# A change to a kernel

A Trainium2 kernel in raw Bass. Each change is traced through the code before it is run; then its result is given, and at the end why.

## The inputs

From the reference program:

~~~python
kernel_name = 'mk_flamingo_gated_d1_seqx_r2_c6c78f'
~~~

The reference program's inputs, by name, type and shape:

~~~text
x: float32 [8, 512, 512]
ctx_1024: float32 [8, 512, 512]
g_xattn: float32 [1]
g_ffn: float32 [1]
L0_xattn_Wq: float32 [512, 512]
L0_xattn_Wk: float32 [512, 512]
L0_xattn_Wv: float32 [512, 512]
L0_xattn_Wo: float32 [512, 512]
L0_xattn_bo: float32 [512]
L0_ffn_gate_w: float32 [512, 8]
L0_ffn_Wu: float32 [8, 512, 128]
L0_ffn_Wv: float32 [8, 512, 128]
L0_ffn_Wo: float32 [8, 128, 512]
~~~

## The kernel

This version passes the check below. Parts that the changes do not touch are left out, as marked.

~~~python
import concourse.bass as bass
from concourse import mybir
from contextlib import ExitStack
F32 = mybir.dt.float32
F16 = mybir.dt.float16
U32 = mybir.dt.uint32
ALU = mybir.AluOpType
ACT = mybir.ActivationFunctionType
AXX = mybir.AxisListType.X
P = 128
XS = 16.0
WS = 256.0
EPS = 1e-5
LN_CHAIN = 6
class Count:
    def __init__(self, value=0):
        self.value = value
    def take(self, n=1):
        now = self.value
        self.value = now + n
        return now
# ... lines 22 to 25 left out
def layernorm_factors(pool, link, stats, work, cst, rs, nb, n):
# ... lines 27 to 32 left out
    pool.tensor_tensor(a, d, d, ALU.mult)
    pool.tensor_scalar(m2, m2, 1.0 / n, EPS, ALU.mult, ALU.add)
    link(pool.tensor_scalar(s, s, -0.5, None, ALU.mult))
    link(pool.tensor_tensor(a, a, quarter, ALU.mult))
    link(pool.tensor_tensor(v, a, m2, ALU.add))
# ... lines 38 to 43 stand in the diff
    names += [(n, g) for g in (-2, -1) for n in "qk"]
    def side(g):
        b, j = divmod(g, 4)
        tiles = (4 * (b + 1) + 2 * (j % 2), 4 * (b + 1) + 2 * (j % 2) + 1)
        if b == B - 1:
            return [], []
        return tuple([("x", t), ("c", t)] if j < 2 else [("v", t)] for t in tiles)
    for g in range(steps):
# ... lines 52 to 56 left out
        if b:
            names.append(("oT", g - 4))
        first, second = side(g)
        names += first
        if j == 1 and b >= 2:
            names.append(("ranks", b - 2))
# ... lines 63 to 74 stand in the diff
    E, _, R = wu.shape
    HD = 64
    KC = D // P
    TT = S // P
    K = 2
# ... lines 80 to 82 left out
    TILES = B * TT
    SC2 = XS * XS
    SHIFT = 44.0
    QS = 1.0 / WS
    UR = 2 * P
    ROWS = B * S
# ... lines 89 to 94 stand in the diff
    PASSES = ((0, 0), (0, 1), (1, 0))
    xt = x.rearrange("b (t p) d -> b t p d", p=P)
    ct = ctx_in.rearrange("b (t p) d -> b t p d", p=P)
    out_t = out.rearrange("b (t p) d -> (b t) p d", p=P)
    out_rows = out.rearrange("b s d -> (b s) d")
    table = nc.dram_tensor("expert_rows", (E * REGION + P, ROW // 2), U32, kind="Internal").ap()
    fw_dram = {n: nc.dram_tensor(f"f{n}_split", (P, 2, E, D), F16, kind="Internal").ap() for n in "uvo"}
    uses = bank_uses(B, TT)
    use = {name: k for k, name in enumerate(uses)}
    hi_uses = {name: k for k, name in enumerate(n for n in uses if n[0] in ("x", "c", "v", "q", "k", "oT"))}
    ctx = ExitStack()
    with ctx:
        sb = lambda name, shape, dt=F32: ctx.enter_context(nc.sbuf_tensor(name, shape, dt))
        ps = lambda name, shape, dt=F32: ctx.enter_context(nc.psum_tensor(name, shape, dt))
        sem = lambda name: ctx.enter_context(nc.semaphore(name))
# ... lines 110 to 120 left out
        xn = sb("xn", [P, 2, D])
# ... lines 122 to 130 left out
        O = [sb(f"O{r}", [P, TT, D]) for r in range(2)]
        oT = (sb("oT_hi", [P, KC, P], F16), sb("oT_lo", [P, KC, P], F16))
        second = sb("second_norm", [P, RING * ROW + 4 * D + 2 * D + 4 * D], F16)
        at = Count()
        take = lambda n: second[:, at.take(n):at.value]
# ... lines 136 to 176 left out
        pos_st = sb("pos_staged", [P, 2, TK], U32)
        base = sb("base", [P, E])
        out_rank = sb("outsider_rank", [P, 2, K, E])
        out_pos = sb("outsider_places", [P, K, E], U32)
# ... lines 181 to 201 stand in the diff
        xg_words = xg.rearrange("p r k c -> p (r k) c").bitcast(U32).rearrange("p (r k) c -> p r k c", k=K)
        xg_head = xg[:, :, :, 0:HEAD].rearrange("p r k c -> p (r k) c").bitcast(F32)
        uT = heads[:, XG * K * ROW:XG * K * ROW + 8 * D].rearrange("p (r a n) -> p r a n", r=2, a=2)
# ... lines 205 to 223 left out
        prefix_st = sem("zero_rows_stored")
# ... lines 225 to 235 left out
        evacuated = sem("general_bank_evacuated")
# ... lines 237 to 241 left out
        st_filled = sem("scores_filled")
# ... lines 243 to 250 left out
        x2_st = [sem(f"x2_stored{k}") for k in range(2)]
# ... lines 252 to 264 left out
        outsider_st = sem("outsider_numbers_stored")
        pos_ready = sem("places_ready")
        scattered = [[sem(f"rows_scattered{r}{h}") for h in range(2)] for r in range(2)]
        fw_ld = [sem(f"f_weights_loaded{k}") for k in range(3)]
        fw_hi = sem("f_weight_hi_written")
# ... lines 270 to 277 stand in the diff
        w_sel = sem("unit_scales_ready")
        ids_ready = sem("unit_row_numbers_ready")
# ... lines 280 to 283 left out
        added = [sem(f"results_added{r}") for r in range(2)]
        QK_DMAS = 12
        STEPS = B * 4
# ... lines 287 to 298 left out
        def _(sp):
# ... lines 300 to 302 left out
            def arrange(g):
                s, _ = slot_and_use(g + 2)
                for n, (one, two) in (("q", (Q1, Q2)), ("k", (K1, K2))):
                    sp.wait_ge(evacuated, use[n, g] + 1)
# ... lines 307 to 313 left out
            def max_rows(g):
                s, _ = slot_and_use(g)
# ... lines 316 to 319 left out
            def load_residual(n):
                k = n % 2
                since(sp, x2_st[k], n // 2 * 16)
                since(sp, xn2_ready, 2 * (n - 1))
                sp.dma_start(X2[:, k, :], xt[n // TT, n % TT]).then_inc(x2_ld[k], 16)
            def store_x2(n):
                k = n % 2
                sp.wait_ge(evacuated, use["out", n] + 1)
                sp.dma_start(out_t[n], X2[:, k, :]).then_inc(x2_st[k], 16)
            def turn(n):
                k = n % 2
                sp.wait_ge(row_split, n + 1)
                if n >= 2:
                    sp.wait_ge(filled, use["logits", n - 2] + 1)
                for a in range(2):
                    sp.dma_start_transpose(x2T[:, k, a], row_part(n, a)).then_inc(x2_turned[k], 16)
# ... lines 336 to 370 left out
            def step(b, j):
# ... lines 372 to 397 left out
                if g == STEPS - 6:
                    sp.wait_ge(filled, use["k", g - 1] + 1)
                    sp.wait_ge(filled, use["c", TILES - 1] + 1)
# ... lines 401 to 405 left out
                if g == STEPS - 2:
                    sp.wait_ge(filled, use["k", STEPS - 3] + 1)
                    load_split("o")
# ... lines 409 to 439 stand in the diff
            links, holds = Count(0), Count(0)
            def link(ins):
                ins.then_inc(pool_chain, 1)
                pool.wait_ge(pool_chain, links.take() + 1)
            def hold():
                since(pool, held, holds.value)
                nc.gpsimd.tensor_tensor(junk[:], C["ones32"][:, 0:1], C["ones32"][:, 0:1], ALU.mult).then_inc(held, 1)
                holds.take()
            def factors(b):
                pool.wait_ge(stats_ready, (b + 1) * TT)
                layernorm_factors(nc.gpsimd, link, stats, work, C["ln"], rs[:], nb[:], D).then_inc(ln_ready, 1)
            def factors2(n):
                k = n % 2
                pool.wait_ge(x2_stat, n + 1)
                v, y, r_, b_ = (ln2[:, k, i:i + 1] for i in range(4))
                link(nc.gpsimd.tensor_scalar(v, mv[:, k, 1:2], EPS, None, ALU.add))
                link(nc.gpsimd.tensor_tensor(y, v, C["ln"][:, 1, 0:1], ALU.pow))
                link(nc.gpsimd.tensor_scalar(r_, y, XS, None, ALU.mult))
                nc.gpsimd.tensor_scalar(b_, mv[:, k, 0:1], r_, -1.0, ALU.mult, ALU.mult).then_inc(ln2_ready, 1)
            def add_bias(n):
                k = n % 2
                pool.wait_ge(x2_ld[k], (n // 2 + 1) * 16)
                nc.gpsimd.tensor_tensor(X2[:, k, :], X2[:, k, :], tgbo[:], ALU.add).then_inc(xb_ready, 1)
            def row_lo(n):
                pool.wait_ge(xn2_ready, 2 * n + 2)
                nc.gpsimd.tensor_tensor(row_part(n, 1), xn2, row_part(n, 0), ALU.subtract).then_inc(row_split, 1)
            def scatter(w, h):
                pool.wait_ge(pos_ready, w + 1)
                hold()
                for t in (2 * h, 2 * h + 1):
                    for k in range(K):
                        c = t * K + k
                        nc.gpsimd.indirect_dma_start(table, bass.IndirectOffsetOnAxis(pos_st[:, w % 2, c:c + 1], 0),
                                                     row_words[:, (TT * w + t) % RING, :], None) \
                            .then_inc(scattered[w % 2][h], 16)
# ... lines 475 to 490 left out
            nc.gpsimd.tensor_scalar(tgbo[:], tgbo[:], gate[:, 1:2], None, ALU.mult).then_inc(tgbo_ready, 1)
            pool.wait_ge(tgbo_ready, 1)
            pool.wait_ge(prefix_st, 16)
            def step(b, j):
# ... lines 495 to 499 left out
                for hh in range(2):
                    hd = b * HB + 2 * j + hh
                    for c in (2, 3):
                        pool.wait_ge(ph_ready, hd * 4 + c + 1)
                        nc.gpsimd.tensor_tensor(Pl[:, hh, c, :], P32[:, c, :], Ph[:, hh, c, :],
                                                ALU.subtract).then_inc(pl_pool, 1)
# ... lines 506 to 512 left out
                if j == 3 and b < B - 2:
                    factors(b + 2)
# ... lines 515 to 546 stand in the diff
                return G[:, use[name] % 2, :]
            def hi_part(name, dst, scale):
                act.wait_ge(filled, use[name] + 1)
                src = bank(name)
                if dst.shape[-1] != S:
                    src = src.rearrange("p (c n) -> p c n", c=dst.shape[1])
                nc.scalar.activation(dst, src, ACT.Copy, scale=scale).then_inc(hi_done, 1)
# ... lines 554 to 560 left out
            def exps(hd, hh, *which):
                for c in which:
                    act.wait_ge(st_filled, hd * 4 + c + 1)
# ... lines 564 to 582 left out
            def project_hi(n, g):
                if g > -2:
                    s, turn = slot_and_use(g + 1)
                    act.wait_ge(qk_dma[s], turn * QK_DMAS * 16)
                hi_part((n, g), native[n][0][:], QS)
            def normalise2(n):
                k = n % 2
                act.wait_ge(ln2_ready, n + 1)
                since(act, row_split, n)
                factor = dict(scale=ln2[:, k, 2:3], bias=ln2[:, k, 3:4])
                nc.scalar.activation(xn2, X2[:, k, :], ACT.Identity, **factor).then_inc(xn2_ready, 1)
                if n >= RING:
                    act.wait_ge(*scatters_of(n - RING))
                nc.scalar.activation(row_part(n, 0), X2[:, k, :], ACT.Identity, **factor).then_inc(xn2_ready, 1)
            def gap_exp(w):
                act.wait_ge(gap_ready, w + 1)
                nc.scalar.activation(gexp[:], gap[:], ACT.Exp).then_inc(exp_ready, 1)
# ... lines 600 to 652 left out
                if more:
                    side(ahead + 1)
# ... lines 655 to 667 stand in the diff
            def results(s):
                r = s % 2
                act.wait_ge(w_sel, s + 1)
                since(act, added[r], (s // 2 - 1) * 2 * 16)
                for k in range(K):
                    act.wait_ge(y_filled, s * K + k + 1)
                    nc.scalar.activation(y_sb[:, s % YR, k, :], Y[r][k], ACT.Identity,
# ... lines 675 to 680 stand in the diff
                    unit_hi(s + 1)
                act.wait_ge(s_done, s + 1)
                since(act, y_filled, (s - 1) * K)
                nc.scalar.activation(sT[0][:, s % 2 * UR:(s % 2 + 1) * UR], s32, ACT.Copy).then_inc(s_hi, 1)
# ... lines 685 to 688 left out
        def _(dve):
            links = Count(0)
            def link(ins):
                ins.then_inc(chain, 1)
                dve.wait_ge(chain, links.take() + 1)
            def bank(name):
                return G[:, use[name] % 2, :]
            def lo_part(name, dst, hi_view, scale):
                dve.wait_ge(hi_done, hi_uses[name] + 1)
                src = bank(name)
                if dst.shape[-1] != S:
                    src = src.rearrange("p (c n) -> p c n", c=dst.shape[1])
                nc.vector.scalar_tensor_tensor(out=dst, in0=src, scalar=scale, in1=hi_view,
                                               op0=ALU.mult, op1=ALU.subtract).then_inc(evacuated, 1)
# ... lines 703 to 741 left out
            def x2_rows(n):
                k = n % 2
                dve.wait_ge(filled, use["out", n] + 1)
                dve.wait_ge(xb_ready, n + 1)
                nc.vector.scalar_tensor_tensor(out=X2[:, k, :], in0=bank(("out", n)), scalar=gate[:, 2:3],
                                               in1=X2[:, k, :], op0=ALU.mult, op1=ALU.add).then_inc(evacuated, 1)
                dve.wait_ge(evacuated, use["out", n] + 1)
                link(nc.vector.bn_stats(row_stats[:], X2[:, k, :]))
                since(dve, ln2_ready, n - 1)
                nc.vector.bn_aggr(mv[:, k, :], row_stats[:]).then_inc(x2_stat, 1)
# ... lines 752 to 762 left out
            def take_logits(n):
                dve.wait_ge(filled, use["logits", n] + 1)
                nc.vector.tensor_scalar(lg[:, n % TT, :], bank(("logits", n))[:, 0:E], 1.0 / (XS * WS), None,
                                        ALU.mult).then_inc(evacuated, 1)
            def best_two(w):
# ... lines 768 to 783 left out
            def take_ranks(w):
                dve.wait_ge(filled, use["ranks", w] + 1)
                nc.vector.tensor_copy(rk[:].rearrange("p t e -> p (t e)"), bank(("ranks", w))[:, 0:(TT + 1) * E]) \
                    .then_inc(evacuated, 1)
            def places(w):
                dve.wait_ge(exp_ready, w + 1)
                link(nc.vector.tensor_scalar(den[:], gexp[:], 1.0, None, ALU.add))
                first, other = (w12[:, :, k:k + 1].rearrange("p t o -> p (t o)") for k in range(K))
                link(nc.vector.reciprocal(first, den[:]))
                dve.wait_ge(evacuated, use["ranks", w] + 1)
# ... lines 794 to 806 left out
                if w >= 2:
                    for h in range(2):
                        dve.wait_ge(scattered[w % 2][h], w // 2 * 2 * K * 16)
                nc.vector.tensor_copy(pos_st[:, w % 2], pos_f[:]).then_inc(pos_ready, 1)
            def outsiders():
                number = C["tokid"][:, 0:K].unsqueeze(2).to_broadcast([P, K, E])
                spare_place = C["spare_place"][:].rearrange("p (t e) -> p t e", e=E)
                list_row = C["start"][:].unsqueeze(1).to_broadcast([P, K, E])
                before, good = out_rank[:, 0], out_rank[:, 1]
                nc.vector.tensor_copy(out_head[:, :, 0:1].rearrange("p t o -> p (t o)"), C["tokid"][:, 0:K])
                link(nc.vector.tensor_tensor(before, rk[:, 0:K, :], number, ALU.subtract))
                nc.vector.tensor_scalar(good, both[:, 0:K, :], 1.0, None, ALU.is_lt)
                link(nc.vector.tensor_tensor(before, before, list_row, ALU.add))
                link(nc.vector.tensor_scalar(before, before, -1.0, float(ROW // 8), ALU.add, ALU.mult))
# ... lines 821 to 873 stand in the diff
                turned_lo(n)
                weight_lo("qkvo"[n], n)
# ... lines 876 to 879 left out
            nc.vector.tensor_scalar(gate[:, 2:3], gate[:, 1:2], 1.0 / (XS * WS), None, ALU.mult).then_inc(gate_ready, 1)
            dve.wait_ge(tanh2_done, 1)
            nc.vector.tensor_scalar(gate2[:, 2:3], gate2[:, 1:2], 1.0 / (XS * WS), None, ALU.mult).then_inc(gate_ready, 1)
            nc.vector.tensor_copy(base[:], C["start"][:]).then_inc(gate_ready, 1)
# ... lines 884 to 886 left out
            nc.vector.scalar_tensor_tensor(out=Wg[1][:], in0=g_stage[:], scalar=WS, in1=Wg[0][:], op0=ALU.mult,
                                           op1=ALU.subtract).then_inc(gw_ready, 1)
# ... lines 889 to 899 left out
            dve.wait_ge(prefix_st, 16)
            def step(b, j):
# ... lines 902 to 955 left out
                    side(ahead + 1)
                if j == 1 and b >= 2:
# ... lines 958 to 977 stand in the diff
            def unit_weights(s):
# ... lines 979 to 995 stand in the diff
                if s < UNITS - 1:
                    unit_lo(s + 1)
                dve.wait_ge(a_done, s + 1)
                dve.wait_ge(v_filled, s + 1)
                nc.vector.scalar_tensor_tensor(out=s32, in0=th, scalar=XS * 0.5 / (XS * WS) ** 2,
                                               in1=Vp, op0=ALU.mult, op1=ALU.mult).then_inc(s_done, 1)
                dve.wait_ge(s_hi, s + 1)
                half = slice(s % 2 * UR, (s % 2 + 1) * UR)
                nc.vector.tensor_tensor(sT[1][:, half], s32, sT[0][:, half], ALU.subtract).then_inc(s_lo, 1)
                if s < UNITS - 1:
# ... lines 1006 to 1014 stand in the diff
                for n in range(n0, n1):
                    a, m = parts[n]
# ... lines 1017 to 1020 left out
            def transposes(name, src):
                g = bank(name)
                for c in range(KC):
                    last = nc.tensor.transpose(g[:, c * P:(c + 1) * P], src[:, c * P:(c + 1) * P], C["ident"][:])
                last.then_inc(filled, 1)
# ... lines 1026 to 1039 left out
            def row_max_scores(g, k):
                s, turn = slot_and_use(g)
# ... lines 1042 to 1080 left out
            def out_project(n):
                g = bank(("out", n))
                pe.wait_ge(evacuated, use["oT", n] + 1)
                product(g, split_parts(lambda a, c: oT[a][:, c, :],
                                       lambda m, c: W["o"][m][:, c, :])).then_inc(filled, 1)
            def logits(n):
                g = bank(("logits", n))
                k = n % 2
                pe.wait_ge(x2_turned[k], (n // 2 + 1) * 32)
                parts = [(x2T[:, k, a, c, :], Wg[m][:, c, :]) for c in range(KC) for a, m in PASSES + ((1, 1),)]
                product(g[:, 0:E], parts).then_inc(filled, 1)
            def ranks(w):
                g = bank(("ranks", w))
                pe.wait_ge(both_ready, w + 1)
                for t in range(TT + 1):
                    for k in range(min(t + 1, TT)):
                        last = nc.tensor.matmul(g[:, t * E:(t + 1) * E], C["tri"][:] if k == t else C["ones"][:],
                                                both[:, k, :], start=k == 0, stop=k == min(t, TT - 1))
                last.then_inc(filled, 1)
# ... lines 1100 to 1169 left out
            for b in range(B):
                for j in range(4):
                    step(b, j)
# ... lines 1173 to 1188 stand in the diff
                        for k in range(K):
                            last = nc.tensor.transpose(turned_f[a][:, c * UR + k * P:c * UR + (k + 1) * P],
                                                       xg[:, r, k, HEAD + a * D + c * P:HEAD + a * D + (c + 1) * P], C["ident16"][:])
                    last.then_inc(m_filled, 1)
            def up(n, dst, e, s, done):
# ... lines 1194 to 1198 left out
                last.then_inc(done, 1)
            def down(s, e):
                pe.wait_ge(s_lo, s + 1)
                r = s % 2
                for t in range(K):
                    since(pe, y_taken, (s - 2) * K + t + 1)
                    for a, m in PASSES:
                        w = FW["o"][m][:, bass.ds(e, 1), :].rearrange("p o n -> p (o n)")
                        last = nc.tensor.matmul(Y[r][t], sT[a][:, (r * K + t) * P:(r * K + t + 1) * P], w,
# ... lines 1208 to 1221 stand in the diff
                up("u", U, e, s, u_filled)
                if s < UNITS - 1:
                    unit_transposes(s + 1)
                since(pe, s_done, s)
                up("v", Vp, e, s, v_filled)
# ... lines 1227 to 1232 stand in the diff
def program(nc, x, ctx_1024, g_xattn, g_ffn, wq, wk, wv, wo, bo, gate_w, wu, wvf, wof, out):
    B, S, D = x.shape
    E = wu.shape[0]
    TT, UR, ROWS = S // P, 2 * P, B * S
    UNITS = ROWS * 2 // UR + E - 1
    with ExitStack() as ctx:
        sb = lambda name, shape, dt=F32: ctx.enter_context(nc.sbuf_tensor(name, shape, dt))
        written = ctx.enter_context(nc.semaphore("constants_written"))
        C = {"ident": sb("identity", [P, P]), "ident16": sb("identity16", [P, P], F16),
             "tri": sb("tri", [P, P], F16), "ones": sb("ones", [P, P], F16),
             "ones32": sb("ones32", [P, 1]), "ln": sb("ln_constants", [P, len(LN_CONSTANTS), TT]),
             "iota": sb("expert_numbers", [P, E]), "start": sb("list_starts", [P, E]),
             "thr": sb("block_starts", [P, ROWS // UR]), "unit_no": sb("unit_numbers", [P, UNITS]),
             "tokid": sb("token_numbers", [P, B * TT]), "row_no": sb("window_row_numbers", [P, 2]),
             "spare_place": sb("spare_places", [P, 2 * E]),
             "need": sb("adds_before", [P, UNITS + 1])}
        with nc.sbuf_tensor("wide_ones", [P, P], F32) as wide, nc.sbuf_tensor("above", [P, P], F32) as above, \
                nc.Block() as block:
            @block.vector
            def _(dve):
# ... lines 1253 to 1259 left out
            def _(pool):
                iota = lambda z, step, first, per_row: nc.gpsimd.iota(
# ... lines 1262 to 1283 left out
def kernel(**inputs):
# ... lines 1285 to 1290 left out
    for name in _INS:
        a = _np.ascontiguousarray(inputs[name])
        arrays[f"in_{name}_dram"] = a
        args.append(nc.dram_tensor(f"in_{name}_dram", a.shape, _mybir.dt.from_np(a.dtype), kind="ExternalInput").ap())
# ... lines 1295 to 1298 left out
~~~

## The check

Each version is built for the chip and then run in the instruction-level simulator with its race detector on. The run must end, and the outputs must be finite and agree with the reference within bounds. A version can fail by a data race, a semaphore race, a deadlock, NaN or inf, wrong values, a read of memory that it has not written, or a refusal by the build. The simulator fills memory that was never written with NaN and refuses most reads of bytes that still belong to an earlier tile. The race detector takes semaphore waits and drains, with what follows from them, as order. Queue order serves between TensorE's matmuls and transposes, except in the row-tile case below; on another engine it does not order a compute instruction's write after an earlier compute instruction's read, whatever the distance. It also counts as data races, when nothing orders them, two engines on one PSUM bank and 32-partition quadrant, reads included; two matmuls from different row tiles of one tiling mode into one bank and quadrant; and two Pool instructions in which different Q7 cores both read or both write the same 16 partitions, the cores being counted from each operand's start partition. A wait on an engine's compute instruction covers its earlier compute instructions. Most reads of SBUF or PSUM bytes last written under another tensor's name are refused, padding included.

## Change 1, to the kernel above

~~~diff
--- before.py
+++ after.py
@@ -38,6 +38,18 @@
     link(pool.tensor_tensor(y, v, neg_half, ALU.pow))
     link(pool.tensor_tensor(rs, y, scale, ALU.mult))
     return pool.tensor_tensor(nb, s, rs, ALU.mult)
+GAPS = 8
+def tail_uses(v, first):
+    names = []
+    if 1 <= v <= 4:
+        names.append(("out", first + v - 1))
+    if v <= 3:
+        names.append(("oT", first + v))
+    if v in (0, 1, 3, 4, 5, 6):
+        names.append(("logits", first - 2 + v if v < 2 else first - 3 + v))
+    if v in (2, 7):
+        names.append(("ranks", first // 4 - (v == 2)))
+    return names
 def bank_uses(B, TT):
     steps = 4 * B
     names = [(n, t) for t in range(TT) for n in "xc"] + [("v", t) for t in range(TT)]
@@ -63,12 +75,8 @@
         if b:
             names.append(("out", g - 4))
         names += second
-    for g in range(steps, steps + 6):
-        if g < steps + 4:
-            names += [("oT", g - 4), ("out", g - 4)]
-        names.append(("logits", g - 6))
-        if g % 4 == 1:
-            names.append(("ranks", g // 4 - 2))
+    for v in range(GAPS):
+        names += tail_uses(v, steps - 4)
     return names
 def layer(nc, x, ctx_in, g1, wq, wk, wv, wo, bo, g2, gate_w, wu, wvf, wof, out, C):
     B, S, D = x.shape
@@ -89,6 +97,9 @@
     REGION = UR + ROWS
     BE = ROWS // UR
     UNITS = ROWS * K // UR + E - 1
+    EARLY_BATCHES = B - 2
+    EARLY = -(-(EARLY_BATCHES * S * K - E * (UR - 1)) // UR)
+    LATE = UNITS - EARLY
     HEAD = 8
     ROW = HEAD + 2 * D
     RING, XG, YR = 6, 3, 4
@@ -181,21 +192,36 @@
         out_head = sb("outsider_heads", [P, K, 4])
         junk = sb("junk", [P, 1])
         nt = sb("nt", [P, 2, E])
-        cum = sb("cum", [P, 4, E])
+        cum = sb("cum", [P, 5, E])
         wsel = sb("unit_weights", [P, 4, K])
         wu_s = sb("unit_scales", [P, 2, K])
         spare_h = Ph[:].rearrange("p h t s -> p (h t s)").bitcast(F32)
         at = Count()
         take = lambda n: spare_h[:, at.take(n):at.value]
-        ue, unit_expert, unit_off, need = (take(UNITS) if k == 0 else take(UNITS).bitcast(U32) for k in range(4))
-        uw = take(7 * UNITS).rearrange("p (k u) -> p k u", k=7)
-        ids = take(K * UNITS).bitcast(U32).rearrange("p (u k) -> p u k", k=K)
-        valid = take(K * UNITS).rearrange("p (u k) -> p u k", k=K)
+        l_ue, l_expert, l_off, l_need = (take(LATE) if k == 0 else take(LATE).bitcast(U32) for k in range(4))
+        uw = take(8 * LATE).rearrange("p (k u) -> p k u", k=8)
+        l_ids = take(K * LATE).bitcast(U32).rearrange("p (u k) -> p u k", k=K)
+        valid = take(K * LATE).rearrange("p (u k) -> p u k", k=K)
+        spare_n = xn[:].rearrange("p k d -> p (k d)")
+        at = Count()
+        take = lambda n: spare_n[:, at.take(n):at.value]
+        e_ue, e_expert, e_off, e_need = (take(EARLY) if k == 0 else take(EARLY).bitcast(U32) for k in range(4))
+        e_uw = take(3 * EARLY).rearrange("p (k u) -> p k u", k=3)
+        e_ids = take(K * EARLY).bitcast(U32).rearrange("p (u k) -> p u k", k=K)
+        e_cmp = take(E * BE).rearrange("p (e b) -> p e b", e=E)
+        e_ucmp, e_ucmp2 = (take(EARLY * E).rearrange("p (u e) -> p u e", e=E) for _ in range(2))
+        e_cum = take(4 * E).rearrange("p (k e) -> p k e", k=4)
+        e_up_to = take(E)
+        used = take(E)
+        def listed(early, late, s):
+            return early[:, s:s + 1] if s < EARLY else late[:, s - EARLY:s - EARLY + 1]
+        def ids_of(s):
+            return e_ids[:, s, :] if s < EARLY else l_ids[:, s - EARLY, :]
         p32 = P32[:].rearrange("p t s -> p (t s)")
         cmp = p32[:, 0:E * BE].rearrange("p (e b) -> p e b", e=E)
-        ucmp = p32[:, E * BE:E * BE + UNITS * E].rearrange("p (u e) -> p u e", e=E)
-        ucmp2 = p32[:, E * BE + UNITS * E:E * BE + 2 * UNITS * E].rearrange("p (u e) -> p u e", e=E)
-        spare = p32[:, E * BE + 2 * UNITS * E:4 * S]
+        ucmp = p32[:, E * BE:E * BE + LATE * E].rearrange("p (u e) -> p u e", e=E)
+        ucmp2 = p32[:, E * BE + LATE * E:E * BE + 2 * LATE * E].rearrange("p (u e) -> p u e", e=E)
+        spare = p32[:, E * BE + 2 * LATE * E:4 * S]
         th, s32 = spare[:, 0:UR], spare[:, UR:2 * UR]
         sT = [spare[:, (2 + a) * UR:(3 + a) * UR].bitcast(F16) for a in range(2)]
         xg = heads[:, 0:XG * K * ROW].rearrange("p (r k c) -> p r k c", r=XG, k=K)
@@ -270,8 +296,8 @@
         fw_lo = sem("f_weight_lo_written")
         fw_st = [sem(f"f_weights_stored{k}") for k in range(3)]
         fw_back = {n: sem(f"f{n}_split_loaded") for n in "uvo"}
+        early_ready = sem("early_table_ready")
         table_ready = sem("unit_table_ready")
-        need_ready = sem("needed_adds_ready")
         rows_ld = [sem(f"unit_rows_loaded{r}") for r in range(XG)]
         m_filled = sem("unit_rows_turned")
         t_hi, t_lo = sem("unit_hi_written"), sem("unit_lo_written")
@@ -409,31 +435,44 @@
             for b in range(B):
                 for j in range(4):
                     step(b, j)
-            for g in range(STEPS, STEPS + 5):
-                if g < STEPS + 4:
-                    load_residual(g - 4)
-                turn(g - 5)
-                if g < STEPS + 4:
-                    store_x2(g - 4)
-            sp.wait_ge(table_ready, 2)
-            sp.wait_ge(outsider_st, E * K * 16)
-            sp.wait_ge(prefix_st, 16)
-            for r in range(2):
-                for h in range(2):
-                    sp.wait_ge(scattered[r][h], B // 2 * 2 * K * 16)
             def unit_rows(s):
                 r = s % XG
                 if s >= XG:
                     sp.wait_ge(m_filled, 2 * (s - XG) + 2)
                     sp.wait_ge(w_sel, s - XG + 1)
                     sp.wait_ge(ids_ready, s - XG + 1)
-                first = sp.value_load(unit_off[0:1, s:s + 1], min_val=0, max_val=E * REGION - UR)
+                first = sp.value_load(listed(e_off, l_off, s)[0:1], min_val=0, max_val=E * REGION - UR)
                 sp.dma_start(xg_words[:, r], table[bass.ds(first, UR), :].rearrange("(p k) c -> p k c", k=K)) \
                     .then_inc(rows_ld[r], 16)
+            def between(v):
+                n = TILES - TT + v
+                if v == 0:
+                    turn(n - 1)
+                if v < 4:
+                    load_residual(n)
+                if 1 <= v <= 4:
+                    store_x2(n - 1)
+                if 2 <= v <= 5:
+                    turn(n - 2)
+            sp.wait_ge(early_ready, 3)
+            sp.wait_ge(st_filled, STEPS * 8)
+            for r in range(2):
+                for h in range(2):
+                    sp.wait_ge(scattered[r][h], EARLY_BATCHES // 2 * 2 * K * 16)
+            for s in range(XG):
+                unit_rows(s)
             for s in range(UNITS):
-                unit_rows(s)
+                if s < GAPS:
+                    between(s)
+                if s + XG == EARLY:
+                    sp.wait_ge(table_ready, 3)
+                    sp.wait_ge(outsider_st, E * K * 16)
+                    for r in range(2):
+                        for h in range(2):
+                            sp.wait_ge(scattered[r][h], B // 2 * 2 * K * 16)
+                if s + XG < UNITS:
+                    unit_rows(s + XG)
             for r in range(2):
-                sp.wait_ge(x2_st[r], TILES // 2 * 16)
                 sp.wait_ge(added[r], (UNITS + 1 - r) // 2 * 2 * 16)
         @block.gpsimd
         def _(pool):
@@ -515,32 +554,45 @@
             for b in range(B):
                 for j in range(4):
                     step(b, j)
-            for g in range(STEPS, STEPS + 7):
-                if g < STEPS + 5:
-                    factors2(g - 5)
-                if g < STEPS + 4:
-                    add_bias(g - 4)
-                if g < STEPS + 5:
-                    row_lo(g - 5)
-                if g % 4 == 2:
-                    scatter(g // 4 - 2, 0)
-                    scatter(g // 4 - 2, 1)
-            for r in range(2):
-                pool.wait_ge(x2_st[r], TILES // 2 * 16)
-            pool.wait_ge(need_ready, 1)
-            def unit(s):
+            def between(v):
+                n = TILES - TT + v
+                if v == 0:
+                    factors2(n - 1)
+                if v < 4:
+                    add_bias(n)
+                if v == 0:
+                    row_lo(n - 1)
+                if 2 <= v <= 5:
+                    factors2(n - 2)
+                    row_lo(n - 2)
+                if v in (3, 8):
+                    scatter(B - 2 + v // 8, 0)
+                    scatter(B - 2 + v // 8, 1)
+            def unit_add(s):
                 pool.wait_ge(ids_ready, s + 1)
-                if s:
+                if s in (0, EARLY):
+                    for r in range(2):
+                        pool.wait_ge(x2_st[r], (EARLY_BATCHES * TT if s == 0 else TILES) // 2 * 16)
+                if s and (s < 3 or s == EARLY):
                     pool.wait_ge(added[(s - 1) % 2], ((s - 1) // 2 + 1) * 2 * 16)
+                elif s:
+                    wanted = pool.value_load(listed(e_need, l_need, s)[0:1], min_val=2 * 16, max_val=32 * UNITS)
+                    pool.wait_ge(added[(s - 1) % 2], wanted)
                 hold()
                 pool.wait_ge(y_taken, K * (s + 1))
                 since(pool, added[s % 2], s // 2 * 2 * 16)
                 for k in range(K):
-                    nc.gpsimd.indirect_dma_start(out_rows, bass.IndirectOffsetOnAxis(ids[:, s, k:k + 1], 0),
+                    nc.gpsimd.indirect_dma_start(out_rows, bass.IndirectOffsetOnAxis(ids_of(s)[:, k:k + 1], 0),
                                                  y_sb[:, s % YR, k, :], None, compute_op=ALU.add) \
                         .then_inc(added[s % 2], 16)
-            for s in range(UNITS):
-                unit(s)
+            pool.wait_ge(early_ready, 3)
+            for v in range(UNITS + 1):
+                if v <= GAPS:
+                    between(v)
+                if v == EARLY:
+                    pool.wait_ge(table_ready, 3)
+                if v:
+                    unit_add(v - 1)
         @block.scalar
         def _(act):
             def bank(name):
@@ -655,13 +707,16 @@
             for b in range(B):
                 for j in range(4):
                     step(b, j)
-            for g in range(STEPS, STEPS + 6):
-                if g < STEPS + 4:
-                    hi_part(("oT", g - 4), oT[0][:], 1.0)
-                if g < STEPS + 5:
-                    normalise2(g - 5)
-                if g % 4 == 1:
-                    gap_exp(g // 4 - 2)
+            def between(v):
+                n = TILES - TT + v
+                if v < 4:
+                    hi_part(("oT", n), oT[0][:], 1.0)
+                if v == 0:
+                    normalise2(n - 1)
+                if 2 <= v <= 5:
+                    normalise2(n - 2)
+                if v in (1, 6):
+                    gap_exp(B - 2 + v // 6)
             def unit_hi(s):
                 act.wait_ge(m_filled, 2 * s + 1)
                 nc.scalar.activation(uT[:, s % 2, 0, :], turned_f[0], ACT.Copy).then_inc(t_hi, 1)
@@ -675,6 +730,8 @@
                                          scale=wu_s[:, r, k:k + 1]).then_inc(y_taken, 1)
             unit_hi(0)
             for s in range(UNITS):
+                if s < GAPS:
+                    between(s)
                 act.wait_ge(u_filled, s + 1)
                 nc.scalar.activation(th, U, ACT.Tanh, scale=0.5 / (XS * WS)).then_inc(tanh_ready, 1)
                 if s < UNITS - 1:
@@ -821,53 +878,88 @@
                 link(nc.vector.tensor_tensor(before, before, spare_place, ALU.subtract))
                 link(nc.vector.tensor_tensor(before, before, good, ALU.mult))
                 nc.vector.tensor_tensor(out_pos[:], before, spare_place, ALU.add).then_inc(outsider_ready, 1)
+            def running_sum(z):
+                for k, d in enumerate((1, 2, 4)):
+                    nc.vector.tensor_copy(z[:, k + 1, 0:d], z[:, k, 0:d])
+                    link(nc.vector.tensor_tensor(z[:, k + 1, d:E], z[:, k, d:E], z[:, k, 0:E - d], ALU.add))
             def unit_table():
-                spread_e = lambda z: z.unsqueeze(1).to_broadcast([P, UNITS, E])
-                spread_u = lambda z: z.unsqueeze(2).to_broadcast([P, UNITS, E])
-                before, block_, limit, off, over, blocks, flag = (uw[:, k, :] for k in range(7))
+                spread_e = lambda z: z.unsqueeze(1).to_broadcast([P, LATE, E])
+                spread_u = lambda z: z.unsqueeze(2).to_broadcast([P, LATE, E])
+                number = C["unit_no"][:, 0:LATE]
+                first_, block_, limit, off, over, blocks, flag, done = (uw[:, k, :] for k in range(8))
                 link(nc.vector.tensor_tensor(nt[:, 0, :], base[:], C["start"][:], ALU.subtract))
                 nc.vector.tensor_scalar(nt[:, 1, :], nt[:, 0, :], float(-UR), None, ALU.add)
                 link(nc.vector.tensor_tensor(cmp, nt[:, 0, :].unsqueeze(2).to_broadcast([P, E, BE]),
                                              C["thr"][:].unsqueeze(1).to_broadcast([P, E, BE]), ALU.is_gt))
-                link(nc.vector.tensor_reduce(cum[:, 0, :], cmp, AXX, ALU.add))
-                for k, d in enumerate((1, 2, 4)):
-                    nc.vector.tensor_copy(cum[:, k + 1, 0:d], cum[:, k, 0:d])
-                    link(nc.vector.tensor_tensor(cum[:, k + 1, d:E], cum[:, k, d:E], cum[:, k, 0:E - d], ALU.add))
-                link(nc.vector.tensor_tensor(ucmp, spread_e(cum[:, 3, :]), spread_u(C["unit_no"][:]), ALU.is_le))
+                link(nc.vector.tensor_reduce(cum[:, 4, :], cmp, AXX, ALU.add))
+                link(nc.vector.tensor_tensor(cum[:, 0, :], cum[:, 4, :], used, ALU.subtract))
+                running_sum(cum)
+                link(nc.vector.tensor_tensor(ucmp, spread_e(cum[:, 3, :]), spread_u(number), ALU.is_le))
                 nc.vector.tensor_reduce(limit, ucmp, AXX, ALU.add)
                 link(nc.vector.tensor_tensor(ucmp2, ucmp, spread_e(cum[:, 0, :]), ALU.mult))
-                link(nc.vector.tensor_reduce(before, ucmp2, AXX, ALU.add))
-                nc.vector.tensor_scalar(ue, limit, float(E - 1), None, ALU.min)
-                link(nc.vector.tensor_tensor(block_, C["unit_no"][:], before, ALU.subtract))
-                nc.vector.tensor_copy(unit_expert, ue).then_inc(table_ready, 1)
-                nc.vector.tensor_tensor(over, limit, ue, ALU.subtract)
-                link(nc.vector.tensor_tensor(ucmp, spread_e(C["iota"][:]), spread_u(ue), ALU.is_equal))
+                link(nc.vector.tensor_reduce(first_, ucmp2, AXX, ALU.add))
+                nc.vector.tensor_scalar(l_ue, limit, float(E - 1), None, ALU.min)
+                link(nc.vector.tensor_tensor(block_, number, first_, ALU.subtract))
+                nc.vector.tensor_copy(l_expert, l_ue).then_inc(table_ready, 1)
+                nc.vector.tensor_tensor(over, limit, l_ue, ALU.subtract)
+                link(nc.vector.tensor_tensor(ucmp, spread_e(C["iota"][:]), spread_u(l_ue), ALU.is_equal))
                 nc.vector.tensor_scalar(flag, block_, 0.0, None, ALU.is_equal)
                 link(nc.vector.tensor_tensor(ucmp2, ucmp, spread_e(cum[:, 0, :]), ALU.mult))
                 link(nc.vector.tensor_reduce(blocks, ucmp2, AXX, ALU.add))
+                link(nc.vector.tensor_tensor(ucmp2, ucmp, spread_e(used), ALU.mult))
+                nc.vector.tensor_reduce(done, ucmp2, AXX, ALU.add)
+                link(nc.vector.tensor_tensor(blocks, blocks, flag, ALU.mult))
                 nc.vector.tensor_tensor(ucmp, ucmp, spread_e(nt[:, 1, :]), ALU.mult)
-                link(nc.vector.tensor_tensor(blocks, blocks, flag, ALU.mult))
+                link(nc.vector.tensor_tensor(block_, block_, blocks, ALU.add))
                 nc.vector.tensor_reduce(limit, ucmp, AXX, ALU.add)
-                link(nc.vector.tensor_tensor(block_, block_, blocks, ALU.add))
+                link(nc.vector.tensor_tensor(block_, block_, done, ALU.add))
                 link(nc.vector.tensor_scalar(block_, block_, -1.0, float(UR), ALU.add, ALU.mult))
                 link(nc.vector.tensor_tensor(limit, limit, block_, ALU.min))
-                link(nc.vector.scalar_tensor_tensor(out=off, in0=ue, scalar=float(REGION), in1=limit,
+                link(nc.vector.scalar_tensor_tensor(out=off, in0=l_ue, scalar=float(REGION), in1=limit,
                                                     op0=ALU.mult, op1=ALU.add))
-                nc.vector.tensor_scalar(unit_off, off, float(UR), None, ALU.add).then_inc(table_ready, 1)
+                nc.vector.tensor_scalar(l_off, off, float(UR), None, ALU.add).then_inc(table_ready, 1)
                 nc.vector.tensor_tensor(block_, block_, limit, ALU.subtract)
-                step_ = flag[:, 0:UNITS - 1]
-                link(nc.vector.tensor_tensor(step_, off[:, 1:UNITS], off[:, 0:UNITS - 1], ALU.subtract))
+                step_ = flag[:, 0:LATE - 1]
+                link(nc.vector.tensor_tensor(step_, off[:, 1:LATE], off[:, 0:LATE - 1], ALU.subtract))
                 link(nc.vector.scalar_tensor_tensor(out=block_, in0=over, scalar=float(ROWS), in1=block_,
                                                     op0=ALU.mult, op1=ALU.add))
-                nc.vector.tensor_tensor(valid, C["row_no"][:].unsqueeze(1).to_broadcast([P, UNITS, K]),
-                                        block_.unsqueeze(2).to_broadcast([P, UNITS, K]), ALU.is_ge)
-                link(nc.vector.tensor_tensor(before[:, 0:UNITS - 1], ue[:, 1:UNITS], ue[:, 0:UNITS - 1], ALU.not_equal))
-                link(nc.vector.tensor_scalar(blocks[:, 0:UNITS - 1], step_, float(-UR), None, ALU.is_gt))
-                link(nc.vector.scalar_tensor_tensor(out=step_, in0=step_, scalar=float(UR), in1=blocks[:, 0:UNITS - 1],
+                nc.vector.tensor_tensor(valid, C["row_no"][:].unsqueeze(1).to_broadcast([P, LATE, K]),
+                                        block_.unsqueeze(2).to_broadcast([P, LATE, K]), ALU.is_ge)
+                link(nc.vector.tensor_tensor(first_[:, 0:LATE - 1], l_ue[:, 1:LATE], l_ue[:, 0:LATE - 1], ALU.not_equal))
+                link(nc.vector.tensor_scalar(blocks[:, 0:LATE - 1], step_, float(-UR), None, ALU.is_gt))
+                link(nc.vector.scalar_tensor_tensor(out=step_, in0=step_, scalar=float(UR), in1=blocks[:, 0:LATE - 1],
                                                     op0=ALU.is_lt, op1=ALU.mult))
-                link(nc.vector.tensor_tensor(step_, step_, before[:, 0:UNITS - 1], ALU.max))
-                nc.vector.scalar_tensor_tensor(out=need[:, 1:UNITS], in0=step_, scalar=32.0, in1=C["need"][:, 0:UNITS - 1],
-                                               op0=ALU.mult, op1=ALU.add).then_inc(need_ready, 1)
+                link(nc.vector.tensor_tensor(step_, step_, first_[:, 0:LATE - 1], ALU.max))
+                nc.vector.scalar_tensor_tensor(out=l_need[:, 1:LATE], in0=step_, scalar=32.0,
+                                               in1=C["need"][:, EARLY:UNITS - 1],
+                                               op0=ALU.mult, op1=ALU.add).then_inc(table_ready, 1)
+            def early_table():
+                spread_e = lambda z: z.unsqueeze(1).to_broadcast([P, EARLY, E])
+                spread_u = lambda z: z.unsqueeze(2).to_broadcast([P, EARLY, E])
+                number = C["unit_no"][:, 0:EARLY]
+                first_, block_, other = (e_uw[:, k, :] for k in range(3))
+                link(nc.vector.tensor_tensor(nt[:, 0, :], base[:], C["start"][:], ALU.subtract))
+                link(nc.vector.tensor_scalar(nt[:, 0, :], nt[:, 0, :], float(-UR), None, ALU.add))
+                link(nc.vector.tensor_tensor(e_cmp, nt[:, 0, :].unsqueeze(2).to_broadcast([P, E, BE]),
+                                             C["thr"][:].unsqueeze(1).to_broadcast([P, E, BE]), ALU.is_ge))
+                link(nc.vector.tensor_reduce(e_cum[:, 0, :], e_cmp, AXX, ALU.add))
+                running_sum(e_cum)
+                nc.vector.tensor_scalar(e_up_to, e_cum[:, 3, :], float(EARLY), None, ALU.min)
+                link(nc.vector.tensor_tensor(e_ucmp, spread_e(e_cum[:, 3, :]), spread_u(number), ALU.is_le))
+                nc.vector.tensor_copy(used[:, 0:1], e_up_to[:, 0:1])
+                nc.vector.tensor_tensor(used[:, 1:E], e_up_to[:, 1:E], e_up_to[:, 0:E - 1], ALU.subtract)
+                nc.vector.tensor_reduce(e_ue, e_ucmp, AXX, ALU.add)
+                link(nc.vector.tensor_tensor(e_ucmp2, e_ucmp, spread_e(e_cum[:, 0, :]), ALU.mult))
+                link(nc.vector.tensor_reduce(first_, e_ucmp2, AXX, ALU.add))
+                nc.vector.tensor_copy(e_expert, e_ue).then_inc(early_ready, 1)
+                nc.vector.tensor_tensor(other[:, 0:EARLY - 1], e_ue[:, 1:EARLY], e_ue[:, 0:EARLY - 1], ALU.not_equal)
+                link(nc.vector.tensor_tensor(block_, number, first_, ALU.subtract))
+                link(nc.vector.tensor_scalar(block_, block_, 1.0, float(UR), ALU.add, ALU.mult))
+                nc.vector.scalar_tensor_tensor(out=e_off, in0=e_ue, scalar=float(REGION), in1=block_,
+                                               op0=ALU.mult, op1=ALU.add).then_inc(early_ready, 1)
+                nc.vector.scalar_tensor_tensor(out=e_need[:, 1:EARLY], in0=other[:, 0:EARLY - 1], scalar=32.0,
+                                               in1=C["need"][:, 0:EARLY - 1],
+                                               op0=ALU.mult, op1=ALU.add).then_inc(early_ready, 1)
             for n in range(TT):
                 statistics(n)
             for n in range(TT):
@@ -958,20 +1050,27 @@
                     places(b - 2)
                 if g == 9:
                     outsiders()
+                if g == STEPS - 2:
+                    early_table()
             for b in range(B):
                 for j in range(4):
                     step(b, j)
             head_out(B * HB - 1, (B - 1) % 2)
-            for g in range(STEPS, STEPS + 6):
-                if g < STEPS + 4:
-                    lo_part(("oT", g - 4), oT[1][:], oT[0][:], 1.0)
-                    x2_rows(g - 4)
-                take_logits(g - 6)
-                if g % 4 == 1:
-                    best_two(g // 4 - 2)
-                    take_ranks(g // 4 - 2)
-                    places(g // 4 - 2)
-            unit_table()
+            def between(v):
+                n = TILES - TT + v
+                if 1 <= v <= 4:
+                    x2_rows(n - 1)
+                if v < 4:
+                    lo_part(("oT", n), oT[1][:], oT[0][:], 1.0)
+                if v in (0, 1, 3, 4, 5, 6):
+                    take_logits(n - 2 if v < 2 else n - 3)
+                if v in (1, 6):
+                    best_two(B - 2 + v // 6)
+                if v in (2, 7):
+                    take_ranks(B - 2 + v // 7)
+                    places(B - 2 + v // 7)
+                if v == 7:
+                    unit_table()
             def unit_lo(s):
                 dve.wait_ge(m_filled, 2 * s + 2)
                 nc.vector.tensor_copy(uT[:, s % 2, 1, :], turned_f[1]).then_inc(t_lo, 1)
@@ -979,17 +1078,25 @@
                 r = s % XG
                 column = lambda i: xg_head[:, r * K:(r + 1) * K, i:i + 1].rearrange("p k o -> p (k o)")
                 dve.wait_ge(rows_ld[r], (s // XG + 1) * 16)
-                nc.vector.tensor_copy(ids[:, s, :], column(0)).then_inc(ids_ready, 1)
-                nc.vector.scalar_tensor_tensor(out=wsel[:, 0, :], in0=column(3), scalar=ue[:, s:s + 1], in1=column(1),
+                nc.vector.tensor_copy(ids_of(s), column(0)).then_inc(ids_ready, 1)
+                expert = listed(e_ue, l_ue, s)
+                nc.vector.scalar_tensor_tensor(out=wsel[:, 0, :], in0=column(3), scalar=expert, in1=column(1),
                                                op0=ALU.is_equal, op1=ALU.mult)
-                link(nc.vector.scalar_tensor_tensor(out=wsel[:, 1, :], in0=column(3), scalar=ue[:, s:s + 1], in1=column(2),
+                link(nc.vector.scalar_tensor_tensor(out=wsel[:, 1, :], in0=column(3), scalar=expert, in1=column(2),
                                                     op0=ALU.not_equal, op1=ALU.mult))
-                link(nc.vector.tensor_tensor(wsel[:, 2, :], wsel[:, 0, :], wsel[:, 1, :], ALU.add))
+                if s >= EARLY:
+                    link(nc.vector.tensor_tensor(wsel[:, 2, :], wsel[:, 0, :], wsel[:, 1, :], ALU.add))
                 since(dve, y_taken, (s - 1) * K)
-                nc.vector.tensor_tensor(wu_s[:, s % 2, :], wsel[:, 2, :], valid[:, s, :], ALU.mult).then_inc(w_sel, 1)
+                if s < EARLY:
+                    nc.vector.tensor_tensor(wu_s[:, s % 2, :], wsel[:, 0, :], wsel[:, 1, :], ALU.add).then_inc(w_sel, 1)
+                else:
+                    nc.vector.tensor_tensor(wu_s[:, s % 2, :], wsel[:, 2, :], valid[:, s - EARLY, :],
+                                            ALU.mult).then_inc(w_sel, 1)
             unit_lo(0)
             unit_weights(0)
             for s in range(UNITS):
+                if s < GAPS:
+                    between(s)
                 dve.wait_ge(tanh_ready, s + 1)
                 nc.vector.scalar_tensor_tensor(out=th, in0=th, scalar=1.0, in1=U,
                                                op0=ALU.add, op1=ALU.mult).then_inc(a_done, 1)
@@ -1006,9 +1113,12 @@
                     unit_weights(s + 1)
         @block.tensor
         def _(pe):
+            units_turned = Count(0)
             def bank(name):
                 u = use[name]
                 since(pe, evacuated, u - 1)
+                if units_turned.value:
+                    pe.wait_ge(t_lo if u % 2 else t_hi, units_turned.value)
                 return G[:, u % 2, :]
             def product(out_, parts, n0=0, n1=None):
                 n1 = len(parts) if n1 is None else n1
@@ -1173,16 +1283,23 @@
             for t in range(TT):
                 weighted(B * HB - 1, t)
             pe.wait_ge(o_ready, B * HB)
-            for g in range(STEPS, STEPS + 6):
-                if g < STEPS + 4:
-                    transposes(("oT", g - 4), O[(B - 1) % 2][:, g - STEPS, :])
-                    out_project(g - 4)
-                logits(g - 6)
-                if g % 4 == 1:
-                    ranks(g // 4 - 2)
+            def between(v):
+                for name in tail_uses(v, TILES - TT):
+                    what, n = name
+                    if what == "out":
+                        out_project(n)
+                    elif what == "oT":
+                        transposes(name, O[(B - 1) % 2][:, v, :])
+                    elif what == "logits":
+                        logits(n)
+                    else:
+                        ranks(n)
             def unit_transposes(s):
                 r = s % XG
+                units_turned.take()
                 pe.wait_ge(rows_ld[r], (s // XG + 1) * 16)
+                pe.wait_ge(evacuated, use["oT", TILES - TT] if s == 0 else 1 + max(
+                    use[name] for v in range(min(s, GAPS)) for name in tail_uses(v, TILES - TT)))
                 for a, taken in ((0, t_hi), (1, t_lo)):
                     since(pe, taken, s)
                     for c in range(KC):
@@ -1208,14 +1325,15 @@
                                                 start=(a, m) == PASSES[0], stop=(a, m) == PASSES[-1])
                     last.then_inc(y_filled, 1)
             def expert_of(s):
-                return pe.value_load(unit_expert[0:1, s:s + 1], min_val=0, max_val=E - 1)
-            pe.wait_ge(table_ready, 1)
-            pe.wait_ge(evacuated, len(uses))
+                return pe.value_load(listed(e_expert, l_expert, s)[0:1], min_val=0, max_val=E - 1)
+            pe.wait_ge(early_ready, 1)
             unit_transposes(0)
             for n in "uvo":
                 pe.wait_ge(fw_back[n], 16)
             e = expert_of(0)
             for s in range(UNITS):
+                if s < GAPS:
+                    between(s)
                 pe.wait_ge(t_hi, s + 1)
                 pe.wait_ge(t_lo, s + 1)
                 since(pe, a_done, s)
@@ -1227,6 +1345,8 @@
                 if s:
                     down(s - 1, e_before)
                 e_before = e
+                if s == EARLY - 1:
+                    pe.wait_ge(table_ready, 1)
                 if s < UNITS - 1:
                     e = expert_of(s + 1)
             down(UNITS - 1, e_before)
~~~

### Trace

Step 1. The hunks in order.
- GAPS and `tail_uses` list the general-bank uses of eight gaps. `bank_uses` takes its tail from them, so the order of uses of G becomes out, oT, logits, ranks.
- EARLY_BATCHES, EARLY and LATE are new. They size the tables.
- `cum` grows to 5. The late table sits in Ph, the early table with its work areas in xn, and the late comparison areas in P32.
- `early_ready` replaces `need_ready`.
- SP: `unit_rows` reads `e_off` or `l_off`. The tail becomes `between(v)` inside the unit loop, behind new waits on `early_ready`, `st_filled` and `scattered`.
- Pool: `between(v)`, and `unit_add` with a wait on a loaded value for `added`.
- ACT: `between(v)` inside the unit loop.
- DVE: `running_sum`, `unit_table` for the late units, `early_table` at STEPS - 2, `between(v)`, and `listed` operands.
- PE: `bank` also waits on `t_hi`/`t_lo`; `between`; `unit_transposes` waits on `evacuated`; expert numbers come from two tables.

Step 2. Sizes. The input list prints the extents. `running_sum` with 1, 2, 4 fits E = 8, and D = S = 512 fits the use of banks. B = 4 would give EARLY = ceil((2048 - 2040)/256) = 1, so `s + XG == EARLY` would never hold. B = 8 gives EARLY = ceil(4104/256) = 17, UNITS = 39 and LATE = 22. B = 8 is taken for the numbers, so STEPS = TILES = 32. The early table in xn then takes 68 + 51 + 34 + 128 + 272 + 32 + 8 + 8 = 601 of 1024 words. It fits.

Step 3. Does the early table hold enough full blocks? At g = STEPS - 2, `places` has run for batches 0 to B - 3, which is 6 batches and 6144 entries. At most 8 * 255 of them lie in partial blocks, so at least 4104 rows, hence 17 blocks, are full. `e_off` puts block 0 at UR, where the late formula with `(block_ - 1) * UR`, plus UR, puts it as well. Inside `early_table`, `e_up_to` has no link of its own, but the linked `e_ucmp` after it waits on a later DVE instruction and so covers it before `used` reads it.

Step 4. Do the general banks keep one order on PE and DVE? `tail_uses(1, 28)` gives out 28, oT 29, logits 27. DVE `between(1)` runs `x2_rows(28)`, `lo_part(("oT", 29))`, `take_logits(27)`: the same order. At v = 2 both have out 29, oT 30, ranks 6. The last gap has ranks 7 alone. `unit_transposes(1)` in iteration 0 waits for every use of v = 0, so no DVE read of G is left under it. The order holds.

Step 5. Is `added` safe with `wanted`? `unit_add(s - 1)` has already waited for `(s - 1) // 2 * 2 * 16` on that semaphore, so the smaller possible value is met by completed adds. The contents of `C["need"]` are in lines left out.

Step 6. Now gap 0 across the queues, n = 28. First, what the main loop leaves behind. The removed SP tail at g = 32 ran `load_residual(g - 4)` = 28, then `turn(g - 5)` = 27, then `store_x2(28)`. The removed Pool tail at g = 32 ran `factors2(27)`, `add_bias(28)`, `row_lo(27)`. The main step bodies are left out, but the tails start there, and each count takes one increment per tile. So the main loop ends with residual loads through tile 27 and low rows through tile 26: `x2_ld[0]` has had 14 loads (224) and `row_split` is 27.

Step 7. SP, new order. After the first three `unit_rows`, iteration 0 calls `between(0)`:
`if v == 0: turn(n - 1)` comes first, and `if v < 4: load_residual(n)` second.
`turn(27)` begins with `sp.wait_ge(row_split, n + 1)`, which is `row_split >= 28`. Until that passes, SP does not issue `load_residual(28)`, since an engine's own stream waits in order.

Step 8. Pool, new order. `between(0)` runs `factors2(27)`, then `add_bias(28)`, then `row_lo(27)`. `add_bias(28)` begins with `pool.wait_ge(x2_ld[k], (n // 2 + 1) * 16)`: k = 0 and (14 + 1) * 16 = 240. The only increment that can lift `x2_ld[0]` from 224 to 240 is `load_residual(28)`. The increment of `row_split` to 28 is in `row_lo(27)`, after `add_bias(28)` in the Pool stream.

Step 9. Can some other instruction break this? `row_split` is incremented by `row_lo`; `normalise2` increments `xn2_ready`, and its `since(act, row_split, n)` with n = 27 only needs the 27 that is there. So ACT may finish `normalise2(27)`, but that does not move Pool past its wait for the load. `x2_ld` is incremented by `load_residual` on SP. Were tile 28's load issued earlier in the main loop, the removed tail would have loaded it a second time and put all later `x2_ld[0]` counts off by one load, so that reading does not fit the passing code. The removed SP tail loaded tile 28 before it turned tile 27, which is why the same Pool order then ended. With the new SP order there is a cycle: SP at `row_split >= 28`, Pool at `x2_ld[0] >= 240`.

Step 10. Does the cycle depend on B? With n = TILES - TT, `turn(n - 1)` waits for n and the load of n stands behind it for every B. It does not depend on timing either: both streams reach these waits on every schedule.

Step 11. Could something fail earlier? The early `unit_rows` wait for `st_filled` at STEPS * 8, so heads has no remaining score reader. They also wait for `scattered` at 3 * 64 = 192 each, while `places(6)` waits for that same count before giving `scatter(6)` its places, so those increments cannot mix. PE waits for `o_ready` before the units. `early_table` writes xn under its own name, after the last side tiles have been evacuated. Nothing printed there shows a race.

Step 12. PE continues through `between(0)`, since tile 26 was turned in the main loop. In `between(1)` it stops at `logits(27)`, which needs the transpose from `turn(27)`. DVE stops at `x2_rows(28)`, whose `xb_ready` needs `add_bias(28)`. The stop therefore spreads to every engine.

Step 13. Weighing: the SP and Pool cycle in gap 0 is certain and comes before any unit result is added. The unseen `C["need"]` and the loaded waits would matter only later. The forecast is a hang with SP at `turn(27)` and Pool at `add_bias(28)`.

Verdict before the run: it deadlocks (chance of passing: 3 in 100).

### Result

The version deadlocked.

~~~text
DeadlockException: Deadlock detected!
simulate(): machine quiescent with 14 timeline(s) still parked — deadlock:
  Core 0: PL waits for SP, SP waits for PL.
  Core 0: PL is stuck at I-2705 (TensorTensor, kernel.py:501): residual_loaded0 (Sem150) is 224 and must be >= 240. SP I-1067 (DMACopy, kernel.py:350) would add 16, but comes 4 instructions after I-1062, where SP is stuck; 1 more instruction would add to it.
  Core 0: SP is stuck at I-1062 (EventSemaphore, just before kernel.py:361): xn2_
~~~

## Trying a fix

Steps 6 to 9 found it: SP, in `turn(27)`, waits on a semaphore whose name is cut; Pool's `add_bias(28)` needs 240, sees 224. The same slip stands in Pool gap 2: `add_bias(30)` needs `normalise2(28)`, hence `factors2(28)` behind it. Loads must precede turns, factors biases.

~~~diff
--- before.py
+++ after.py
@@ -447,8 +447,8 @@
             def between(v):
                 n = TILES - TT + v
+                if v < 4:
+                    load_residual(n)
                 if v == 0:
                     turn(n - 1)
-                if v < 4:
-                    load_residual(n)
                 if 1 <= v <= 4:
                     store_x2(n - 1)
@@ -559,11 +559,11 @@
                 if v == 0:
                     factors2(n - 1)
+                if 2 <= v <= 5:
+                    factors2(n - 2)
+                    row_lo(n - 2)
                 if v < 4:
                     add_bias(n)
                 if v == 0:
                     row_lo(n - 1)
-                if 2 <= v <= 5:
-                    factors2(n - 2)
-                    row_lo(n - 2)
                 if v in (3, 8):
                     scatter(B - 2 + v // 8, 0)
~~~

Load 28 now needs only work of the main loop, so Pool reaches `row_lo(27)` and SP can turn tile 27. In gaps 2 and 3 the factors and low rows of tiles 28 and 29 precede the biases of 30 and 31, which opens `xn2_ready` at 58 and 60 for those loads. No count or space changes. A race on table or output rows, or a wrong unseen `C["need"]`, may still show, but passing is likelier than not. Chance of passing: 66 in 100.

The patched version passed the check.

The run confirms that neither wait cycle is left: it ended without a race and within bounds, though not on a chip. The patch cures both. The gap 0 hunk restores the old tail's order; the gap 2 hunk puts factors, then low row, before the bias. It gives up only a turn of tile 27 ahead of load 28; `row_lo(28)` waits for the 58 that load 30 needs anyway. Neither hunk was run alone.

## Why change 1 failed

The rule comes from the code: each queue stops at an unmet wait, so an increment that stands behind one queue's wait cannot free the queue it waits for. SP's blocked wait is `row_split`, since the message has SP waiting for Pool and `row_lo` increments that semaphore.

The old tail protected these lines: `load_residual(g - 4)` stood before `turn(g - 5)` on SP, and `factors2(g - 5)` before `add_bias(g - 4)` on Pool. The second rule is that a residual load into a slot needs that slot's earlier tile normalised, so the earlier tile's factors must precede the bias of the new one.

A chip would hang too (not run); the Trainium skill's page on debugging hangs lists unsatisfiable semaphore waits as a cause.

The trace in hindsight. The forecast was right. Steps 7 and 8 decided it, and the message bears them out.

Step 8 stands: the one more adder that the message counts is likely tile 30's load, which comes after tile 28's in SP's stream and so cannot be the one that lifts 224 to 240. Step 3 is false where the late formula "puts it as well": for late number 0 the code adds `blocks`, so with `done` 0 the place is min(rows, blocks * UR). Step 12 names the wrong wait for PE's stop in `logits(27)`: before `logits(27)` can need the transpose, `bank` waits for out 28's evacuation, blocked at `x2_rows(28)`. The trace missed the v = 2 cycle, which no run showed, since the patched version mends it together with the first.

Steps 5 and 11 rest partly on left-out lines; 224 fits step 2's B = 8.

To carry over. When per-tile work is regrouped into gaps on several queues, write each queue's waits and increments for the first gaps side by side and check that no queue waits for an increment standing behind another queue's wait which itself needs, directly or through further queues, an increment standing behind the first wait; repeat for every later gap whose order differs.
